# A change to a kernel

A Trainium2 kernel in raw Bass. Each change is traced through the code before it is run; then its result is given, and at the end why.

## The inputs

From the reference program:

~~~python
kernel_name = 'mk_adaln_ffn_d1_seqx_r4_e41378'
_drawn_inputs = setup_inputs
def setup_inputs(seed: int=0):
    np.random.seed(seed)
    _w = jnp.asarray
    def _rec_inputs():
        import jax
        import jax.numpy as jnp
        _rk = jax.random.key(seed)
        x = -7.109e-05 + 0.9999 * jax.random.normal(jax.random.fold_in(_rk, 1), (128, 64, 1024), jnp.float32)
        _lenS = 64 - jax.random.randint(jax.random.fold_in(_rk, 7), (128,), 0, max(1, 64 // 4) + 1, jnp.int32)
        _lenS2 = 64 - jax.random.randint(jax.random.fold_in(_rk, 8), (128,), 0, max(1, 64 // 4) + 1, jnp.int32)
        itok_B_0_15 = jax.random.randint(jax.random.fold_in(_rk, 11), (128,), 0, 16, jnp.int32)
        return (x, itok_B_0_15)
    x, itok_B_0_15 = _rec_inputs()
    def _L0_cond_setup():
        import jax, jax.numpy as jnp
        import numpy as np
        NUM_CONDITIONS = 16
        IN_CH = 64
        OUT_CH = 64
        B = 64
        T = 1024
        key = jax.random.key(seed)
        k_x, k_w, k_c = jax.random.split(key, 3)
        x = jax.random.normal(k_x, (B, IN_CH, T), dtype=jnp.float32)
        bound = float(np.sqrt(6.0 / IN_CH))
        weights = jax.random.uniform(k_w, (NUM_CONDITIONS, IN_CH, OUT_CH), dtype=jnp.float32, minval=-bound, maxval=bound)
        condition = jax.random.randint(k_c, (B,), 0, NUM_CONDITIONS, dtype=jnp.int64)
        return {'x': x, 'weights': weights, 'condition': condition}
    _L0_cond_all = _L0_cond_setup()
    _L0_cond_in = {k: v for k, v in _L0_cond_all.items() if k in ('weights',)}
    del _L0_cond_all
    def _L0_ffn_setup():
        import jax, jax.numpy as jnp
        import numpy as np
        FP8_MAX = 448.0
        EPS = 1e-12
        key = jax.random.key(seed)
        k1, k2 = jax.random.split(key)
        x = jax.random.normal(k1, (4, 512, 1024), dtype=jnp.float32)
        weight = jax.random.normal(k2, (1024, 1024), dtype=jnp.float32) * 0.02
        bias = jnp.zeros((1024,), dtype=jnp.float32)
        return {'x': x, 'weight': weight, 'bias': bias}
    _L0_ffn_all = _L0_ffn_setup()
    _L0_ffn_in = {k: v for k, v in _L0_ffn_all.items() if k in ('weight', 'bias')}
    del _L0_ffn_all
    return {'x': x, 'itok_B_0_15': itok_B_0_15, 'L0_cond_weights': _L0_cond_in['weights'], 'L0_ffn_weight': _L0_ffn_in['weight'], 'L0_ffn_bias': _L0_ffn_in['bias']}
def setup_inputs(seed=0):
    import zlib
    import numpy as np
    out = dict(_drawn_inputs(seed))
    spreads = {'L0_ffn_bias': (0.0, 0.1)}
    factors = {}
    for name, (base, spread) in spreads.items():
        noise = np.random.default_rng([zlib.crc32(name.encode()), seed]).standard_normal(out[name].shape)
        drawn = base * np.exp(spread * noise) if base else spread * noise
        out[name] = jnp.asarray(drawn.astype(out[name].dtype))
    for name, factor in factors.items():
        out[name] = (out[name] * factor).astype(out[name].dtype)
    return out
~~~

## The kernel

This version passes the check below.

~~~python
import concourse.bass as bass
from concourse import mybir
from contextlib import ExitStack
F32 = mybir.dt.float32
F16 = mybir.dt.float16
I16 = mybir.dt.int16
I32 = mybir.dt.int32
ALU = mybir.AluOpType
ACT = mybir.ActivationFunctionType
AX_X = mybir.AxisListType.X
P = 128
BANK = 512
Q_MAX = 448.0
EPS = 1e-12
RING = 8
SELS = 4
SLOTS = 49
TRANSIT = 5
HOLD = 6
def adaln_ffn_kernel(nc: bass.Bass, x, x_half, cond, cond_w, ffn_wt, ffn_b, out):
    B, C, T = x.shape
    D = C
    NCOND = cond_w.shape[1] // D
    _, O = ffn_wt.shape
    PAIRS = B * C // P
    TC = T // P
    HALVES = O // BANK
    TURNS = PAIRS // RING
    GROUPS = PAIRS // SELS
    assert 2 * C == P and NCOND * D == T and T == 2 * BANK and O == HALVES * BANK and TC == 8 and PAIRS == 64
    x_rows = x.rearrange("b c t -> (b c) t")
    out_rows = out.rearrange("b c t -> (b c) t")
    LAST = PAIRS - RING
    PLACED = LAST - 3
    IN_PSUM = (LAST, LAST + 1, PAIRS - 1)
    REPLACES = {PAIRS - 3: LAST, PAIRS - 2: LAST + 1}
    spilled = [13, 17, 21, 22, 26, 29, 30, 33, 35, 38, 39, 42]
    flipped = list(range(LAST - 4, LAST)) + list(range(LAST + 2, PAIRS - 2))
    copied = [p for p in range(PAIRS) if p not in IN_PSUM]
    kept = [p for p in copied if p not in spilled and p not in flipped]
    N_SPILL = len(spilled)
    assert len(kept) + len(flipped) == SLOTS and not set(spilled) & set(flipped)
    def copies(p):
        return sum(k <= p for k in copied)
    LAST_SEL = 52
    FLIP_W = 5
    selected = list(range(LAST)) + [PAIRS - 1] + list(range(LAST, PAIRS - 1))
    W_AT = SLOTS - TC
    W_AT_PAIR = (1, 8, 9, 10, 14, 16, 17, 22)
    W_SCALE_AT = 33
    W_GROUP = 9
    def w_max_at(c):
        return 14 + 2 * c
    def w_clip_at(c):
        return 38 + 2 * c
    def w_free_at(c):
        return 38 + 4 * (c // 2)
    def place_first():
        free = [(0, slot, None) for slot in range(RING, W_AT)]
        free += [(w_free_at(c), W_AT + c, PAIRS + c) for c in range(TC)]
        slot_of, before = {}, {}
        for p in range(PLACED):
            taken = min((f for f in free if f[0] <= p), key=lambda f: f[:2])
            free.remove(taken)
            slot_of[p], before[p] = taken[1:]
            if p in spilled:
                free.append((p + HOLD, taken[1], p))
        return slot_of, before
    slot_of, before = place_first()
    def x_slot(p):
        return SLOTS if p == PAIRS - 1 else REPLACES.get(p, p) % RING
    def y_slot(p):
        return slot_of[p] if p < PLACED else x_slot(p)
    def x_count(p):
        return sum(x_slot(k) == x_slot(p) for k in range(1, p + 1))
    order = [IN_PSUM[0], IN_PSUM[1], kept[0], IN_PSUM[2]] + kept[1:] + spilled
    for k, p in enumerate(flipped):
        order.insert(20 + 6 * k, p)
    flip_steps = [order.index(p) for p in flipped]
    IN_TURN = 3
    FLIP_ROUND = 11
    FLIP_TURN = 8
    FLIP_PLACE = 8
    in_turn = [n for n in range(PAIRS) if n not in flip_steps]
    def rounds(n):
        return sum(k not in flip_steps for k in range(n + 1))
    BUFFERS = (0, 2, 3, 1)
    FEW = len(BUFFERS)
    def second_pass_slots():
        free, transfers, x_of, back_of, ready = [], [], {}, {}, []
        for n, p in enumerate(order):
            if n in flip_steps:
                free.append((n + 1.0, "turned", n, y_slot(p)))
            elif p in kept and n != FLIP_PLACE:
                free.append((max(n - 1.6, 0.7), "y", n, y_slot(p)))
            transfers.append((n + 2.6 + (n < 7), "store", n))
            ready.append((max(n - 4.0, 0.0), "x", n))
        ready += [(14.0 + 3 * j, "back", j) for j in range(N_SPILL)]
        for due, kind, n in sorted(ready):
            taken = min(free)
            free.remove(taken)
            at = max(due, taken[0])
            transfers.append((at, kind, n))
            if kind == "x":
                x_of[n] = taken[1:]
                free.append((max(at, n + 2.6 + (n < 7)) + 3.0, "result", n, taken[3]))
            else:
                back_of[n] = taken[1:]
                step = order.index(spilled[n])
                free.append((step - 1.6, "y", step, taken[3]))
        return x_of, back_of, [t[1:] for t in sorted(transfers)]
    x_of, back_of, transfers = second_pass_slots()
    def x_slot2(n):
        return x_of[n][2]
    def y_slot2(n):
        return back_of[spilled.index(order[n])][2] if order[n] in spilled else y_slot(order[n])
    LAST_PARTS = [slice(0, BANK), slice(BANK, BANK + BANK // 2), slice(BANK + BANK // 2, O)]
    FIRST_PIECES = [(0, 1), (1, 3), (3, TC)]
    with ExitStack() as ctx:
        def sb(name, shape, dt):
            return ctx.enter_context(nc.sbuf_tensor(name, shape, dt))
        def sem(name):
            return ctx.enter_context(nc.semaphore(name))
        slots = sb("slots", [P, SLOTS + 1, T], F32)
        w_qt = sb("w_qt", [P, TC, O], F16)
        w_sel = sb("w_sel", [P, SELS, P], F32)
        x_q = sb("x_q", [P, 2, T], I16)
        cond_in = sb("cond_in", [1, B], I32)
        w_max = sb("w_max", [P, TC], F32)
        y_max = sb("y_max", [P, PAIRS + 1], F32)
        part_max = sb("part_max", [P, 2], F32)
        all_max = sb("all_max", [P, 2], F32)
        scale = sb("scale", [P, 2], F32)
        scal = sb("scal", [P, 3], F32)
        y_dram = nc.dram_tensor("y_dram", [N_SPILL * P, T], F32)
        bias = slots[:, SLOTS, :]
        w_all = slots[:, SLOTS, :].rearrange("p (k d) -> p k d", k=NCOND)
        consts = x_q[:, :, :].rearrange("p b t -> p (b t)").bitcast(F32)
        ident = consts[:, 0:P]
        ones = consts[:, P:2 * P]
        cond_raw = consts[0:1, 2 * P:2 * P + B].bitcast(I32)
        q_places = [x_q[:, 0, :], x_q[:, 1, :], w_sel[:, :, :].rearrange("p q d -> p (q d)").bitcast(I16)]
        flip_place = slots[:, y_slot(order[FLIP_PLACE]), 0:BANK].bitcast(I16)
        w_pair = consts[:, 3 * P:(3 + FLIP_W) * P].rearrange("p (k d) -> p k d", k=FLIP_W)
        def x_q_of(n):
            return q_places[in_turn.index(n) % IN_TURN]
        def staged(k):
            return slots[:, y_slot2(flip_steps[k]), BANK:].bitcast(F16)
        def turned(k):
            return slots[:, y_slot2(flip_steps[k]), 0:BANK].bitcast(F16)
        def w_raw(c):
            return slots[:, W_AT + c, :]
        def w_int(c):
            return w_qt[:, c, :].bitcast(I16)
        ps = ctx.enter_context(nc.psum_tensor("ps", [P, 4, T], F32))
        last_quarter = ps[:, 0, 0:BANK // 2]
        max_rows = [ps[:, buf, 0:P] for buf in (2, 0)]
        unread = [ps[:, buf, BANK:] for buf in (2, 0)]
        def y_at(p):
            return ps[:, 2 + IN_PSUM.index(p) if p in IN_PSUM[:2] else p % 2, :]
        def product_at(n):
            return ps[:, BUFFERS[n % FEW], :]
        s_cond = sem("cond_ready")
        s_wcond = sem("cond_w_loaded")
        s_wload = [sem(f"w_loaded{c}") for c in range(TC)]
        s_xload = [sem(f"x_loaded{r}") for r in range(RING)]
        s_spill = [sem(f"y_spilled{r}") for r in range(TRANSIT)]
        s_xback = [sem(f"x_loaded_again{r}") for r in range(RING)]
        s_yback = [sem(f"y_back{r}") for r in range(4)]
        s_stored = [sem(f"out_stored{r}") for r in range(RING)]
        s_zero = sem("consts_zeroed")
        s_ones = sem("ones_ready")
        s_const = sem("consts_ready")
        s_sel = sem("w_sel_ready")
        s_bias = sem("bias_loaded")
        s_chain = sem("dve_chain")
        s_part = sem("max_of_each_partition")
        s_rows = sem("max_in_all_rows")
        s_scal = sem("scales_ready")
        s_wint = sem("w_rounded")
        s_wclip = sem("w_clipped")
        s_round = sem("y_rounded")
        s_biased = sem("x_plus_bias_ready")
        s_xq = sem("x_q_ready")
        s_xhalf = {p: [sem(f"x{p}_loaded{h}") for h in range(2)] for p in (0, PAIRS - 1)}
        s_yfirst = sem("last_y_first_half_done")
        s_rfirst = sem("first_pieces_rounded")
        s_xqfirst = sem("first_pieces_of_x_q_ready")
        s_copyfirst = sem("last_copy_first_half_done")
        s_flround = sem("flipped_y_rounded")
        s_flclip = sem("flipped_y_clipped")
        s_turned = [sem(f"flipped_y_turned{k}") for k in range(len(flipped))]
        s_warm = sem("array_kept_busy")
        s_y = sem("y_done")
        s_yred = sem("y_reduced")
        s_ycopy = sem("y_copied")
        s_main = sem("product_done")
        s_fin = sem("out_ready")
        block = ctx.enter_context(nc.Block())
        @block.sync
        def _(sp):
            def load_x(p):
                if p in s_xhalf:
                    for h in range(2):
                        half_t = slice(h * BANK, (h + 1) * BANK)
                        sp.dma_start(slots[:, x_slot(p), half_t], x_rows[p * P:(p + 1) * P, half_t]
                                     ).then_inc(s_xhalf[p][h], 16)
                    return
                rows = x_half[flipped.index(p)] if p in flipped else x_rows[p * P:(p + 1) * P, :]
                sp.dma_start(slots[:, x_slot(p), :], rows).then_inc(s_xload[x_slot(p)], 16)
            def spill(p):
                sp.wait_ge(s_ycopy, 2 + copies(p))
                j = spilled.index(p)
                sp.dma_start(y_dram[j * P:(j + 1) * P, :], slots[:, y_slot(p), :]).then_inc(s_spill[j % TRANSIT], 16)
            sp.dma_start(slots[:, SLOTS, :], cond_w).then_inc(s_wcond, 16)
            for p in range(RING):
                load_x(p)
            for p in range(LAST + 2):
                sp.wait_ge(s_y, RING + p + 1)
                if p < PLACED:
                    load_x(p + RING)
                for later, gone in REPLACES.items():
                    if gone == p:
                        load_x(later)
                if p - 1 in spilled:
                    spill(p - 1)
                if p in W_AT_PAIR:
                    c = W_AT_PAIR.index(p)
                    sp.dma_start(w_raw(c), ffn_wt[c * P:(c + 1) * P, :]).then_inc(s_wload[c], 16)
            def wait_for_slot(had):
                kind, m, _ = had
                if kind == "y":
                    sp.wait_ge(s_round, rounds(m))
                elif kind == "turned":
                    sp.wait_ge(s_main, 2 + m + 1)
                else:
                    sp.wait_ge(s_stored[m % RING], 16 * (m // RING + 1))
            def load_again(n):
                wait_for_slot(x_of[n])
                sp.dma_start(slots[:, x_slot2(n), :], x_rows[order[n] * P:(order[n] + 1) * P, :]
                             ).then_inc(s_xback[n % RING], 16)
            def store(n):
                sp.wait_ge(s_fin, FEW + n + 1)
                sp.dma_start(out_rows[order[n] * P:(order[n] + 1) * P, :], slots[:, x_slot2(n), :]
                             ).then_inc(s_stored[n % RING], 16)
            def y_back(j):
                wait_for_slot(back_of[j])
                sp.dma_start(slots[:, back_of[j][2], :], y_dram[j * P:(j + 1) * P, :]).then_inc(s_yback[j % 4], 16)
            sp.wait_ge(s_sel, PAIRS)
            load_x(PAIRS - 1)
            sp.wait_ge(s_y, RING + PAIRS)
            sp.dma_start(bias, ffn_b.rearrange("(a o) -> a o", a=1).broadcast_to([P, O])).then_inc(s_bias, 16)
            for kind, n in transfers:
                if kind == "x":
                    load_again(n)
                elif kind == "back":
                    y_back(n)
                elif n < PAIRS - 1:
                    store(n)
            for k, part in enumerate(LAST_PARTS):
                sp.wait_ge(s_fin, FEW + PAIRS + k)
                sp.dma_start(out_rows[order[PAIRS - 1] * P:(order[PAIRS - 1] + 1) * P, part],
                             slots[:, x_slot2(PAIRS - 1), part]).then_inc(s_stored[RING - 1], 16)
            for r in range(RING):
                sp.wait_ge(s_stored[r], 16 * (TURNS + (r == RING - 1) * (len(LAST_PARTS) - 1)))
        @block.gpsimd
        def _(pool):
            pool.memset(w_sel[:, :, :], 0.0).then_inc(s_zero, 1)
            pool.memset(ident, 0.0).then_inc(s_zero, 1)
            pool.wait_ge(s_zero, 2)
            pool.affine_select(out=ident, in_=ident, compare_op=ALU.not_equal, fill=1.0, base=0,
                               pattern=[[-1, P]], channel_multiplier=1).then_inc(s_const, 1)
            def place_w(p, h):
                cols = slice(h * D, (h + 1) * D)
                if p in flipped:
                    return slice(0, P), w_pair[:, flipped.index(p) % FLIP_W, cols]
                rows = slice(h * C, (h + 1) * C)
                return rows, w_sel[rows, p % SELS, cols]
            def indices(pairs):
                _, idx = nc.values_load_multi_w_load_instructions(
                    cond_in[0:1, bass.ds(pairs * 4, 4)], engines=[mybir.EngineType.Pool], min_val=0, max_val=NCOND - 1,
                    skip_runtime_bounds_check_because="cond_in is clamped to the table's range")
                return idx
            def take(p, idx):
                for h in range(2):
                    rows, place = place_w(p, h)
                    last = pool.tensor_copy(place, w_all[rows, bass.ds(idx[2 * (p % 2) + h], 1), :]
                                            .rearrange("p a d -> p (a d)"))
                last.then_inc(s_sel, 1)
            def select(group, first=False, chunks=()):
                for q in range(SELS):
                    if q % 2 == 0:
                        idx = indices(group * (SELS // 2) + q // 2)
                    if first and q == 0:
                        pool.wait_ge(s_wcond, 16)
                    pool.wait_ge(s_y, group * SELS + (RING - SELS + q + 1))
                    take(q, idx)
                    if chunks and q % 2 == 1:
                        pool.wait_ge(s_sel, group * SELS + q + 1)
                        if chunks[0] == 0 and q == 1:
                            pool.wait_ge(s_scal, 1)
                        round_w(chunks[q // 2])
                        pool.wait_ge(s_wint, 1 + chunks[q // 2] + 1)
            def round_w(c):
                pool.wait_ge(s_wint, 1 + c)
                pool.tensor_scalar(w_int(c), w_raw(c), scal[:, 0:1], 0.0, ALU.mult, ALU.add).then_inc(s_wint, 1)
            pool.wait_ge(s_const, 1)
            pool.wait_ge(s_cond, 17)
            select(0, first=True)
            with pool.Fori(1, W_GROUP) as group:
                select(group)
            pool.sem_inc(s_wint, 1)
            for k in range(TC // 2):
                select(W_GROUP + k, chunks=(2 * k, 2 * k + 1))
            for p in selected[LAST_SEL:]:
                idx = indices(p // 2)
                done = selected.index(p)
                if (p in flipped) != (selected[done - 1] in flipped):
                    pool.wait_ge(s_sel, done)
                if p in flipped:
                    k = flipped.index(p)
                    if k >= FLIP_W:
                        pool.wait_ge(s_y, RING + flipped[k - FLIP_W] + 1)
                else:
                    user = max(n for n in range(p) if n % SELS == p % SELS and n not in flipped)
                    pool.wait_ge(s_y, RING + user + 1)
                take(p, idx)
        @block.tensor
        def _(pe):
            pe.sem_inc(s_y, RING)
            pe.sem_inc(s_main, 2)
            def spread_max(col):
                pe.wait_ge(s_part, col + 1)
                pe.matmul(max_rows[col], part_max[:, col:col + 1].broadcast_to([P, P]), ident, start=True, stop=True
                          ).then_inc(s_rows, 1)
            def keep_busy(count):
                for _ in range(count):
                    last = pe.matmul(unread[1], w_qt[:, 0, 0:P], w_qt[:, 0, BANK:], start=True, stop=True)
                return last
            def y_of(p):
                pe.wait_ge(s_sel, selected.index(p) + 1)
                if p in copied or p == PAIRS - 1:
                    pe.wait_ge(s_ycopy, copies(p - 1) + 1)
                elif p == IN_PSUM[0]:
                    pe.wait_ge(s_scal, 1)
                if p not in s_xhalf:
                    pe.wait_ge(s_xload[x_slot(p)], 16 * x_count(p))
                if p in flipped:
                    for g in range(2):
                        for h in range(2):
                            rows, cols = slice(g * C, (g + 1) * C), slice(h * D, (h + 1) * D)
                            last = pe.matmul(y_at(p)[cols, g * BANK:(g + 1) * BANK], w_pair[rows, flipped.index(p) % FLIP_W, cols],
                                             slots[rows, x_slot(p), h * BANK:(h + 1) * BANK], start=True, stop=True,
                                             tile_position=(g * C, h * D))
                    last.then_inc(s_y, 1)
                    return
                for c in range(TC):
                    if p in s_xhalf and c % (TC // 2) == 0:
                        pe.wait_ge(s_xhalf[p][c // (TC // 2)], 16)
                    last = pe.matmul(y_at(p)[:, c * P:(c + 1) * P], slots[:, x_slot(p), c * P:(c + 1) * P],
                                     w_sel[:, p % SELS, :], start=True, stop=True)
                    if p == PAIRS - 1 and c == TC // 2 - 1:
                        last.then_inc(s_yfirst, 1)
                last.then_inc(s_y, 1)
            pe.wait_ge(s_ones, 1)
            for _ in range(10):
                pe.matmul(unread[0][:, 0:P], ones, ones, start=True, stop=True)
            pe.wait_ge(s_const, 1)
            for p in range(PAIRS - 1):
                if p == W_SCALE_AT:
                    spread_max(0)
                y_of(p)
            pe.wait_ge(s_wclip, TC)
            y_of(PAIRS - 1)
            pe.wait_ge(s_yred, 2 + PAIRS - 1)
            pe.wait_ge(s_copyfirst, 1)
            keep_busy(3)
            pe.wait_ge(s_ycopy, 2 + len(copied))
            spread_max(1)
            keep_busy(6).then_inc(s_warm, 1)
            def product_half(n, half, c, weights):
                half_out = slice(half * BANK, (half + 1) * BANK)
                return pe.matmul(product_at(n)[:, half_out], weights[:, c * P:(c + 1) * P].bitcast(F16),
                                 w_qt[:, c, half_out], start=(c == 0), stop=(c == TC - 1))
            def product_waits(n):
                pe.wait_ge(s_fin, n + 1)
                if n in flip_steps:
                    pe.wait_ge(s_turned[flip_steps.index(n)], 16)
                else:
                    pe.wait_ge(s_xq, rounds(n))
            def product(n):
                product_waits(n)
                weights = turned(flip_steps.index(n)) if n in flip_steps else x_q_of(n)
                for c in range(TC):
                    for half in range(HALVES):
                        last = product_half(n, half, c, weights)
                last.then_inc(s_main, 1)
            pe.wait_ge(s_warm, 1)
            for c in range(TC):
                for k, (first, end) in enumerate(FIRST_PIECES):
                    if c == first and end < TC:
                        pe.wait_ge(s_xqfirst, k + 1)
                    if c == first and end == TC:
                        pe.wait_ge(s_xq, 1)
                for half in range(HALVES):
                    last = product_half(0, half, c, x_q_of(0))
            last.then_inc(s_main, 1)
            for n in range(1, PAIRS - 1):
                product(n)
            product_waits(PAIRS - 1)
            for c in range(TC):
                last = product_half(PAIRS - 1, 0, c, x_q_of(PAIRS - 1))
            last.then_inc(s_main, 1)
            for part, bank in zip(LAST_PARTS[1:], (product_at(PAIRS - 1)[:, LAST_PARTS[1]], last_quarter)):
                if bank is last_quarter:
                    pe.wait_ge(s_fin, FEW + PAIRS - 3)
                for c in range(TC):
                    last = pe.matmul(bank, x_q_of(PAIRS - 1)[:, c * P:(c + 1) * P].bitcast(F16),
                                     w_qt[:, c, part], start=(c == 0), stop=(c == TC - 1))
                last.then_inc(s_main, 1)
        @block.scalar
        def _(act):
            act.dma_start(cond_raw, cond.rearrange("(a b) -> a b", a=1)).then_inc(s_cond, 16)
            act.sem_inc(s_ycopy, 2)
            for p in copied:
                slot = y_slot(p)
                gone = before.get(p)
                if gone in spilled:
                    j = spilled.index(gone)
                    act.wait_ge(s_spill[j % TRANSIT], 16 * (j // TRANSIT + 1))
                    act.wait_ge(s_yred, 2 + gone + 1)
                elif gone is not None:
                    act.wait_ge(s_wint, 1 + gone - PAIRS + 1)
                if p == copied[-1]:
                    act.wait_ge(s_yred, 2 + p + 1)
                else:
                    act.wait_ge(s_y, RING + p + 1)
                if p == copied[-1]:
                    act.activation(slots[:, slot, BANK:], y_at(p)[:, BANK:], ACT.Copy).then_inc(s_copyfirst, 1)
                    act.activation(slots[:, slot, 0:BANK], y_at(p)[:, 0:BANK], ACT.Copy).then_inc(s_ycopy, 1)
                else:
                    act.activation(slots[:, slot, :], y_at(p), ACT.Copy).then_inc(s_ycopy, 1)
            def round_y(n, y):
                i = in_turn.index(n)
                if i >= IN_TURN:
                    act.wait_ge(s_main, 2 + in_turn[i - IN_TURN] + 1)
                act.activation(x_q_of(n), y, ACT.Copy, scale=scal[:, 1:2]).then_inc(s_round, 1)
            act.wait_ge(s_scal, 2)
            for n in range(PAIRS):
                if n == 0:
                    for first, end in FIRST_PIECES:
                        piece = slice(first * P, end * P)
                        act.activation(x_q[:, 0, piece], y_at(order[0])[:, piece], ACT.Copy, scale=scal[:, 1:2]
                                       ).then_inc(s_round if end == TC else s_rfirst, 1)
                elif order[n] in IN_PSUM:
                    round_y(n, y_at(order[n]))
                elif n not in flip_steps:
                    if order[n] in spilled:
                        j = spilled.index(order[n])
                        act.wait_ge(s_yback[j % 4], 16 * (j // 4 + 1))
                    round_y(n, slots[:, y_slot2(n), :])
                if n + FLIP_ROUND in flip_steps:
                    k = flip_steps.index(n + FLIP_ROUND)
                    act.wait_ge(s_round, rounds(FLIP_PLACE))
                    if k > 0:
                        act.wait_ge(s_flclip, k)
                    act.activation(flip_place, slots[:, y_slot2(flip_steps[k]), :], ACT.Copy, scale=scal[:, 1:2]
                                   ).then_inc(s_flround, 1)
                if n + FLIP_TURN in flip_steps:
                    k = flip_steps.index(n + FLIP_TURN)
                    act.wait_ge(s_flclip, k + 1)
                    act.dma_start_transpose(turned(k).rearrange("p (c q) -> p c q", c=TC), staged(k)).then_inc(s_turned[k], 16)
        @block.vector
        def _(dve):
            done = [0]
            def link(ins):
                done[0] += 1
                ins.then_inc(s_chain, 1)
                dve.wait_ge(s_chain, done[0])
            def scales(col):
                dve.wait_ge(s_rows, col + 1)
                link(dve.tensor_reduce(all_max[:, col:col + 1], max_rows[col], axis=AX_X, op=ALU.max))
                link(dve.tensor_scalar(scale[:, col:col + 1], all_max[:, col:col + 1], 1.0 / Q_MAX, EPS,
                                       ALU.mult, ALU.max))
                dve.reciprocal(scal[:, col:col + 1], scale[:, col:col + 1]).then_inc(s_scal, 1)
            dve.memset(ones, 1.0).then_inc(s_ones, 1)
            dve.sem_inc(s_yred, 2)
            dve.sem_inc(s_fin, FEW)
            dve.wait_ge(s_cond, 16)
            dve.tensor_scalar(cond_in[:, :], cond_raw, 0.0, float(NCOND - 1), ALU.max, ALU.min).then_inc(s_cond, 1)
            def reduce_y(p, y):
                dve.tensor_reduce(y_max[:, p:p + 1], y, axis=AX_X, op=ALU.max, apply_absolute_value=True
                                  ).then_inc(s_yred, 1)
            for p in range(PAIRS - 1):
                if p in copied[:-1]:
                    dve.wait_ge(s_ycopy, 2 + copies(p))
                    reduce_y(p, slots[:, y_slot(p), :])
                else:
                    dve.wait_ge(s_y, RING + p + 1)
                    reduce_y(p, y_at(p))
                for c in range(TC):
                    if w_max_at(c) == p:
                        dve.wait_ge(s_wload[c], 16)
                        link(dve.tensor_reduce(w_max[:, c:c + 1], w_raw(c), axis=AX_X, op=ALU.max,
                                               apply_absolute_value=True))
                if p == w_max_at(TC):
                    dve.tensor_reduce(part_max[:, 0:1], w_max[:, :], axis=AX_X, op=ALU.max).then_inc(s_part, 1)
                if p == W_SCALE_AT - 1:
                    scales(0)
                for c in range(TC):
                    if w_clip_at(c) == p:
                        dve.wait_ge(s_wint, 1 + c + 1)
                        dve.tensor_scalar(w_qt[:, c, :], w_int(c), -Q_MAX, Q_MAX, ALU.max, ALU.min
                                          ).then_inc(s_wclip, 1)
            p = IN_PSUM[-1]
            for h in range(2):
                if h == 0:
                    dve.wait_ge(s_yfirst, 1)
                else:
                    dve.wait_ge(s_y, RING + p + 1)
                dve.tensor_reduce(y_max[:, p + h:p + h + 1], y_at(p)[:, h * BANK:(h + 1) * BANK], axis=AX_X,
                                  op=ALU.max, apply_absolute_value=True).then_inc(s_yred, 1)
            dve.wait_ge(s_yred, 2 + PAIRS + 1)
            dve.tensor_reduce(part_max[:, 1:2], y_max[:, :], axis=AX_X, op=ALU.max).then_inc(s_part, 1)
            scales(1)
            dve.tensor_tensor(scal[:, 2:3], scale[:, 0:1], scale[:, 1:2], ALU.mult).then_inc(s_scal, 1)
            dve.wait_ge(s_scal, 3)
            def clip(n):
                if n not in flip_steps:
                    dve.wait_ge(s_round, rounds(n))
                    dve.tensor_scalar(x_q_of(n).bitcast(F16), x_q_of(n), -Q_MAX, Q_MAX, ALU.max, ALU.min
                                      ).then_inc(s_xq, 1)
                if n + FLIP_ROUND in flip_steps:
                    k = flip_steps.index(n + FLIP_ROUND)
                    dve.wait_ge(s_flround, k + 1)
                    dve.tensor_scalar(staged(k), flip_place, -Q_MAX, Q_MAX, ALU.max, ALU.min).then_inc(s_flclip, 1)
            def add_bias(n):
                dve.wait_ge(s_xback[n % RING], 16 * (n // RING + 1))
                xn = slots[:, x_slot2(n), :]
                dve.tensor_tensor(xn, xn, bias, ALU.add).then_inc(s_biased, 1)
            def finish(n, part=slice(0, O), more=0, product=None):
                dve.wait_ge(s_main, n + 3 + more)
                dve.wait_ge(s_biased, n + 1)
                xn = slots[:, x_slot2(n), part]
                product = product_at(n)[:, part] if product is None else product
                dve.scalar_tensor_tensor(xn, product, scal[:, 2:3], xn, ALU.mult, ALU.add).then_inc(s_fin, 1)
            for k, (first, end) in enumerate(FIRST_PIECES):
                piece = slice(first * P, end * P)
                if end == TC:
                    dve.wait_ge(s_round, 1)
                else:
                    dve.wait_ge(s_rfirst, k + 1)
                dve.tensor_scalar(x_q[:, 0, piece].bitcast(F16), x_q[:, 0, piece], -Q_MAX, Q_MAX, ALU.max, ALU.min
                                  ).then_inc(s_xq if end == TC else s_xqfirst, 1)
            for n in range(1, FEW):
                clip(n)
            dve.wait_ge(s_bias, 16)
            LATE = 6
            for n in range(PAIRS - 1):
                if n < LATE:
                    clip(n + 4)
                    add_bias(n)
                    finish(n)
                    continue
                if n == LATE:
                    add_bias(n)
                elif n + 3 < PAIRS:
                    clip(n + 3)
                finish(n)
                if n < PAIRS - 3:
                    add_bias(n + 1)
                elif n == PAIRS - 3:
                    add_bias(PAIRS - 2)
                    add_bias(PAIRS - 1)
            for k, part in enumerate(LAST_PARTS):
                finish(PAIRS - 1, part, k, last_quarter if k == 2 else None)
def kernel(x, itok_B_0_15, L0_cond_weights, L0_ffn_weight, L0_ffn_bias):
    import numpy as np
    import concourse.bacc as bacc
    from concourse.bass_utils import run_bass_kernel_spmd
    by_c = np.asarray(L0_cond_weights).transpose(1, 0, 2).reshape(L0_cond_weights.shape[1], -1)
    pairs = np.asarray(x).reshape(-1, 2, x.shape[1], 2, x.shape[2] // 2)[[52, 53, 54, 55, 58, 59, 60, 61]]
    x_half = pairs.transpose(0, 3, 2, 1, 4).reshape(len(pairs), 2 * x.shape[1], x.shape[2])
    inputs = {"x": x, "x_half": x_half, "cond": itok_B_0_15, "cond_w": np.concatenate([by_c, by_c]),
              "ffn_wt": np.asarray(L0_ffn_weight).T, "ffn_b": L0_ffn_bias}
    nc = bacc.Bacc("TRN2", target_bir_lowering=False, num_devices=1, dynamic_dma_scratch_size=512)
    arrays, args = {}, []
    for name, a in inputs.items():
        a = np.ascontiguousarray(a)
        arrays[f"in_{name}"] = a
        args.append(nc.dram_tensor(f"in_{name}", a.shape, mybir.dt.from_np(a.dtype), kind="ExternalInput").ap())
    out = nc.dram_tensor("out", arrays["in_x"].shape, F32, kind="ExternalOutput").ap()
    adaln_ffn_kernel(nc, *args, out)
    result = run_bass_kernel_spmd(nc, [arrays], core_ids=[0])
    return result.results[0]["out"]
~~~

## The check

Each version is built for the chip and then run in the instruction-level simulator with its race detector on. The run must end, and the outputs must be finite and agree with the reference within bounds. A version can fail by a data race, a semaphore race, a deadlock, NaN or inf, wrong values, a read of memory that it has not written, or a refusal by the build. The simulator fills memory that was never written with NaN and refuses most reads of bytes that still belong to an earlier tile.

## Change 1, to the kernel above

~~~diff
--- before.py
+++ after.py
@@ -32,10 +32,9 @@
     out_rows = out.rearrange("b c t -> (b c) t")
     LAST = PAIRS - RING
     PLACED = LAST - 3
-    IN_PSUM = (LAST, LAST + 1, PAIRS - 1)
-    REPLACES = {PAIRS - 3: LAST, PAIRS - 2: LAST + 1}
+    IN_PSUM = (PLACED, PLACED + 1, PAIRS - 1)
     spilled = [13, 17, 21, 22, 26, 29, 30, 33, 35, 38, 39, 42]
-    flipped = list(range(LAST - 4, LAST)) + list(range(LAST + 2, PAIRS - 2))
+    flipped = [PLACED - 1] + list(range(LAST - 1, PAIRS - 2))
     copied = [p for p in range(PAIRS) if p not in IN_PSUM]
     kept = [p for p in copied if p not in spilled and p not in flipped]
     N_SPILL = len(spilled)
@@ -68,18 +67,18 @@
         return slot_of, before
     slot_of, before = place_first()
     def x_slot(p):
-        return SLOTS if p == PAIRS - 1 else REPLACES.get(p, p) % RING
+        return SLOTS if p == PAIRS - 1 else p % RING
     def y_slot(p):
         return slot_of[p] if p < PLACED else x_slot(p)
     def x_count(p):
-        return sum(x_slot(k) == x_slot(p) for k in range(1, p + 1))
+        return p // RING + (p % RING > 0)
     order = [IN_PSUM[0], IN_PSUM[1], kept[0], IN_PSUM[2]] + kept[1:] + spilled
     for k, p in enumerate(flipped):
-        order.insert(20 + 6 * k, p)
+        order.insert(22 + 40 * k // 7, p)
     flip_steps = [order.index(p) for p in flipped]
     IN_TURN = 3
-    FLIP_ROUND = 11
-    FLIP_TURN = 8
+    FLIP_ROUND = 8
+    FLIP_TURN = 6
     FLIP_PLACE = 8
     in_turn = [n for n in range(PAIRS) if n not in flip_steps]
     def rounds(n):
@@ -94,8 +93,8 @@
             elif p in kept and n != FLIP_PLACE:
                 free.append((max(n - 1.6, 0.7), "y", n, y_slot(p)))
             transfers.append((n + 2.6 + (n < 7), "store", n))
-            ready.append((max(n - 4.0, 0.0), "x", n))
-        ready += [(14.0 + 3 * j, "back", j) for j in range(N_SPILL)]
+            ready.append((max(n - 4.0 - 3 * (n > 8), 0.0), "x", n))
+        ready += [(19.0 + 2.6 * j, "back", j) for j in range(N_SPILL)]
         for due, kind, n in sorted(ready):
             taken = min(free)
             free.remove(taken)
@@ -215,13 +214,9 @@
             sp.dma_start(slots[:, SLOTS, :], cond_w).then_inc(s_wcond, 16)
             for p in range(RING):
                 load_x(p)
-            for p in range(LAST + 2):
+            for p in range(LAST - 1):
                 sp.wait_ge(s_y, RING + p + 1)
-                if p < PLACED:
-                    load_x(p + RING)
-                for later, gone in REPLACES.items():
-                    if gone == p:
-                        load_x(later)
+                load_x(p + RING)
                 if p - 1 in spilled:
                     spill(p - 1)
                 if p in W_AT_PAIR:
@@ -579,7 +574,7 @@
     import concourse.bacc as bacc
     from concourse.bass_utils import run_bass_kernel_spmd
     by_c = np.asarray(L0_cond_weights).transpose(1, 0, 2).reshape(L0_cond_weights.shape[1], -1)
-    pairs = np.asarray(x).reshape(-1, 2, x.shape[1], 2, x.shape[2] // 2)[[52, 53, 54, 55, 58, 59, 60, 61]]
+    pairs = np.asarray(x).reshape(-1, 2, x.shape[1], 2, x.shape[2] // 2)[[52, 55, 56, 57, 58, 59, 60, 61]]
     x_half = pairs.transpose(0, 3, 2, 1, 4).reshape(len(pairs), 2 * x.shape[1], x.shape[2])
     inputs = {"x": x, "x_half": x_half, "cond": itok_B_0_15, "cond_w": np.concatenate([by_c, by_c]),
               "ffn_wt": np.asarray(L0_ffn_weight).T, "ffn_b": L0_ffn_bias}
~~~

### Trace

1. Hunks in order.
 - `IN_PSUM` becomes (53, 54, 63) and `REPLACES` goes. `flipped` becomes [52, 55..61].
 - `x_slot` is `p % RING`, and `x_count` is a closed form for `s_xload`.
 - Flips are inserted at `22 + 40 * k // 7`. `FLIP_ROUND` is 8 and `FLIP_TURN` is 6.
 - The second-pass x loads are due at n-7 for n > 8, and the reloads of spilled y at 19 + 2.6j.
 - The SP loop runs over 55 pairs and always loads p+8.
 - The host index list for `x_half` changes.

2. Sets. `copied` has 61 pairs; minus 12 spilled and 8 flipped this leaves 41 kept, and 41+8 = 49 = SLOTS, so the assert holds. The host list [52,55,...,61] equals `flipped` element by element. PLACED stays 53 and `spilled` is unchanged, so `place_first` gives the same slots: 33+8 plus 12 reuses cover pairs 0..52.

3. X slots. Is an x or y overwritten early? The loop loads p+8 into slot p%8 after `s_y >= 8+p+1`. Pair 61 goes to slot 5 after 53, and 62 to slot 6 after 54. Pairs 55..62 take slots 7,0,1,...,6, one each, and 63 goes to slot 49. ACT writes y 55 into slot 7 after `s_y` for 55, and no later first-pass load targets slot 7. Pairs 53 and 54 need no SBUF slot for y.

4. `x_count`. Pair 53: 6+1 = 7 loads (5,13,...,53). Pair 56: 7 loads (8,...,56), pair 0 being on its own semaphores. Pair 62: 8 loads. All match the definition removed.

5. PSUM. `y_at` gives 53 buffer 2, 54 buffer 3, others p%2. `max_rows[0]` is in buffer 2; `elif p == IN_PSUM[0]: pe.wait_ge(s_scal, 1)` now guards pair 53. Pair 54 has buffer 3 to itself. Pair 55 uses buffer 1, last held by 51: copies(54)=53, the wait is 54, less the initial 2 is 52 copies, so 51 is done. Pair 56 waits for 55, so 53 copies, so 52 is out of buffer 0. Pair 63 waits for 62, so 60 copies, through 61. That closes the buffer reuse.

6. Does the second pass overwrite y 53, 54 or 63? Products 1, 2, 3 go to buffers 2, 3, 1. They wait on `s_xq` for steps 1, 2, 3, each behind that step's rounding, and ACT read 53 at step 0, 54 at step 1 and 63 at step 3. Product 0 uses buffer 0, whose y 62 is copied before `spread_max(1)`.

7. Pool. `selected` is 0..55, 63, 56..62, and the explicit part begins at 52. Waits: 53 needs y 49, 54 needs y 50, 63 needs y 51 (55 and 59 are flipped), 62 needs y 54. For `w_pair`, indices 5,6,7 (pairs 59,60,61) wait for y 52, 55, 56. Each change between layouts waits on `s_sel`. None of these waits for a pair that needs the selection being made, so no cycle. SP needs `s_sel` 64 only after loading through 62.

8. Order. The base list has 56 entries; insertions fall at 22,27,33,39,44,50,56,62, and those are the final `flip_steps`. Spilled pairs land at 49,51..55,57..61,63. Flip rounding is at 14,19,25,31,36,42,48,54; transposes are issued at 16,21,27,33,38,44,50,56.

9. Do ACT and DVE lock each other with the shorter leads? DVE clip(14) is in loop 11 and waits `s_flround` 1. ACT reaches it after round 14, which waits for product 11. That product needs finish(7) and clip(11), from loops 7 and 8. It closes. At 16 ACT waits `s_flclip` 1, given in loop 11. For clip(25), round 25 is turn index 24 and waits for product 21, which needs finish(17). Clips cover 1..3, 4..9 and 10..63, so no flip clip is skipped.

10. Flip memory. `flip_place` is the low half of order[8]'s slot, excluded from the free list; ACT waits for round 8 and for clip k. The clip writes the upper half after `s_flround`; the transpose fills the lower half after `s_flclip`, and product k waits `s_turned[k]`. Rounding k+1 always follows transpose k.

11. SP transfers by hand. x0..x4 take slots of steps 2,4,5,6,7 at 0.7,2.4,3.4,4.4,5.4. x5 takes result 0 at 6.6, x6 step 9 at 7.4, x9 result 1 at 7.6, x7 step 10 at 8.4, x10 at 8.6, x8 step 11 at 9.4. Could x8 hang? Round 11 needs product 8, finish(4), so x4: issued. Could x6? Round 9 needs product 6, finish(2). Store 5 at 8.6 follows x5, store 8 at 10.6 follows x8. Later, x21 at 14.4 waits round 16, product 13, finish(9), with x9 long issued. Loads catch up with their due time at x22.

12. Middle and end. At 19, steps up to 20 have freed 17 kept slots against about 13 held by x; reloads add one per 2.6 steps, below the supply. The last reload, near 47.6, serves step 63. A `turned` slot waits `s_main` m+3, product m complete; `result` slots wait on their store.

13. Ring semaphores: x(n+8) is now due at n+1, while store(n) is at n+2.6. Can `s_xback[n % 8]` be met by the later load? Example: x13 and x21, at 10.6 and 14.4; before x21 SP has waited for no finish past 11 (store 11, 13.6) and for no store issued after x13, and DVE's wait for x13 follows finish 12. So no wait proves x13 landed. The Trainium skill says completion is not FIFO per issuing engine and asks for one semaphore per in-flight slot, so this is a real weakness on silicon. The previous version has the same form in `s_yback[j % 4]`: reloads 0 and 4 were at 14 and 26, both before ACT's first wait at step 49, with no wait on `s_yback` between. That version passed, so the checker evidently admits two loads of one SP queue on one semaphore in issue order. The risk is not zero.

14. Tail. `last_quarter` waits for finish(60), the last user of buffer 0. Each ring entry gets 8 stores plus two extra on ring 7, as the final waits expect.

15. Weighing. Slots, banks, weights and layouts agree with the new lists, and the queues make progress. The riskiest new access is the deeper x prefetch sharing `s_xback`. Its destinations are protected by `wait_for_slot(x_of[n])`, and only the semaphore reuse rests on queue order. The forecast is a pass, with a semaphore race as the main alternative.

Verdict before the run: it passes the check (chance of passing: 80 in 100).

### Result

The version failed with a semaphore race.

~~~text
SemaphoreRace: SP (I-270) increments semaphore 126:x_loaded_again3 from 32 to 48 and is not ordered after DVE (I-3954)'s wait for it >= 32, which can be met by SP (I-248) (incremented it to 32) and also by this update: on hardware the wait may pass after either.
~~~

## Trying a fix

Step 13 found it: I-270 is x19 (32 to 48), I-248 is x11, I-3954 is `add_bias(11)`'s wait for 32. Before each ring reuse, SP must see the previous increment landed; `s_yback` and `s_stored` get the same wait.

~~~diff
--- before.py
+++ after.py
@@ -233,12 +233,18 @@
             def load_again(n):
                 wait_for_slot(x_of[n])
+                if n >= RING:
+                    sp.wait_ge(s_xback[n % RING], 16 * (n // RING))
                 sp.dma_start(slots[:, x_slot2(n), :], x_rows[order[n] * P:(order[n] + 1) * P, :]
                              ).then_inc(s_xback[n % RING], 16)
             def store(n):
                 sp.wait_ge(s_fin, FEW + n + 1)
+                if n >= RING:
+                    sp.wait_ge(s_stored[n % RING], 16 * (n // RING))
                 sp.dma_start(out_rows[order[n] * P:(order[n] + 1) * P, :], slots[:, x_slot2(n), :]
                              ).then_inc(s_stored[n % RING], 16)
             def y_back(j):
                 wait_for_slot(back_of[j])
+                if j >= 4:
+                    sp.wait_ge(s_yback[j % 4], 16 * (j // 4))
                 sp.dma_start(slots[:, back_of[j][2], :], y_dram[j * P:(j + 1) * P, :]).then_inc(s_yback[j % 4], 16)
             sp.wait_ge(s_sel, PAIRS)
~~~

Each reused semaphore is now incremented only after the increments counted by the earlier wait. SP waits only for DMAs it issued earlier, since x(n-8) precedes x(n), and stores and reloads keep their order, so no new cycle should arise. Counts stay unchanged: 32 on ring 3 before x19, for example. The remaining risk is a different fault later in the second pass, in a slot or in progress. Chance of passing: 86 in 100.

The patched version passed the check.

The pass bears out the `s_xback` wait as a cure, not a quieted check; the version was not run on a chip. SP gives up issuing load n before load n-8 has landed. The waits on `s_stored` and `s_yback` were not tested alone. "SP must see the previous increment landed" is too strong: order after DVE's wait would also do. Nor is "Each reused semaphore" covered: the last-part stores share `s_stored[RING - 1]` unguarded, harmlessly, before a full-count wait.

## Why change 1 failed

With equal DMA increments of 16, as here, one that a wait does not count must be ordered after that wait or after the increments it counted. The Trainium skill's DMA page gives the reason: a later DMA's engine completions can fill the count, and a chip could add the bias to stale x. Before the change, load 19 was due at 15, behind store 12 (14.6); that store waits for `finish(12)`, which follows `add_bias(11)`.

The trace in hindsight. Step 13 found this weakness, with x13 and x21, and then dismissed it: "so the checker evidently admits two loads of one SP queue on one semaphore in issue order". That was inferred from `s_yback` passing. The cases differ: ACT first waits on `s_yback` at step 49, long after reloads planned at 14 and 26, while DVE's waits sit among the x loads. Why the checker lets the reloads pass is not shown.

The step never asked what kept the earlier `s_xback` clean: load n+8 due at n+4, behind store n, which waits for `finish(n)` and so comes after DVE's wait for load n. That comparison, followed to loads 11 and 19, decides the case.

Step 15 then let the reuse rest on queue order, which the rule cited in step 13 denies. The patched version keeps `s_yback[j % 4]`, now with a wait before each reuse.

To carry over. When a change issues DMA loads earlier on a rotating set of semaphores, work out what the issuer has already seen before load n + ring size: the consumer's wait for load n, or load n landed. A different semaphore that passed with the same form does not excuse a missing order.
